# A change to a kernel

A Trainium2 kernel in raw Bass. Each change is traced through the code before it is run; then its result is given, and at the end why.

## The inputs

From the reference program:

~~~python
kernel_name = 'mk_prb_d2_jaxref_r4_c7d531'
~~~

The reference program's inputs, by name, type and shape:

~~~text
L0_attn_hidden_states: float32 [4, 1024, 256]
L0_attn_alpha: float32 [1, 1, 256]
L0_attn_fc_w: float32 [256, 256]
L0_attn_fc_b: float32 [256]
L0_attn_fc_r_w: float32 [256, 256]
L0_attn_fc_r_b: float32 [256]
L0_attn_fc_i_w: float32 [256, 256]
L0_attn_fc_i_b: float32 [256]
L0_attn_fc_gate_w: float32 [256, 256]
L0_attn_fc_gate_b: float32 [256]
L0_attn_norm_w: float32 [256]
L0_attn_norm2_w: float32 [256]
L0_attn_mlp_gate_w: float32 [768, 256]
L0_attn_mlp_gate_b: float32 [768]
L0_attn_mlp_fc_w: float32 [768, 256]
L0_attn_mlp_fc_b: float32 [768]
L0_attn_out_w: float32 [256, 768]
L0_attn_out_b: float32 [256]
L0_ffn_fast_b: float32 [16, 16]
L0_ffn_w_fc: float32 [1024, 256]
L0_ffn_w_proj: float32 [256, 1024]
L0_ffn_u: float32 [1024, 16]
L0_ffn_v: float32 [16, 256]
L0_ffn_gate: float32 []
L1_attn_norm_w: float32 [256]
L1_attn_skip_w: float32 [512, 256]
L1_attn_in_w: float32 [512, 256]
L1_attn_conv_w: float32 [512, 4]
L1_attn_conv_b: float32 [512]
L1_attn_wd1: float32 [64, 512]
L1_attn_wd2: float32 [512, 64]
L1_attn_wd2_b: float32 [512]
L1_attn_wB: float32 [16, 512]
L1_attn_wC: float32 [16, 512]
L1_attn_A_log: float32 [512, 16]
L1_attn_W_D: float32 [512]
L1_attn_out_w: float32 [256, 512]
L1_ffn_gate_w: float32 [256, 8]
L1_ffn_gate_b: float32 [8]
L1_ffn_w1: float32 [8, 256, 2048]
L1_ffn_b1: float32 [8, 2048]
L1_ffn_w2: float32 [8, 1024, 256]
L1_ffn_b2: float32 [8, 256]
~~~

## The kernel

This version passes the check below. Parts that the changes do not touch are left out, as marked.

~~~python
import math
from contextlib import ExitStack
import concourse.bass as bass
from concourse import mybir
P = 128
F32 = mybir.dt.float32
F32R = mybir.dt.float32r
BF16 = mybir.dt.bfloat16
I32 = mybir.dt.int32
U32 = mybir.dt.uint32
ALU = mybir.AluOpType
ACT = mybir.ActivationFunctionType
AX_X = mybir.AxisListType.X
NTOK = 4096
SEQ = 1024
D = 256
KD = D // P
T = 512
NCH = NTOK // T
# ... lines 20 to 24 left out
KH = HID // P
# ... lines 26 to 29 left out
BANKS = 8
# ... lines 31 to 42 left out
NE = 8
TOPK = 2
FF = 1024
KF = FF // P
NJ = NTOK // P
NPICK = TOPK * NJ
S = 256
NT = (NTOK * TOPK + NE * (S - 1)) // S
assert NT % 2 == 1
NSLOT = NT * S
TMAX = NTOK // S
# ... lines 54 to 58 left out
    first, n = {}, 1
    for name, times in steps:
        first[name] = n
# ... lines 62 to 69 left out
def layer0(nc, dram):
# ... lines 71 to 87 left out
    with ExitStack() as ctx:
        def sb(name, shape, dt=F32):
            return ctx.enter_context(nc.sbuf_tensor(name, shape, dt))
        def sem(name):
            return ctx.enter_context(nc.semaphore(name))
        bank = [ctx.enter_context(nc.psum_tensor(f"bank{i}", [P, T], F32)) for i in range(BANKS)]
# ... lines 94 to 104 left out
        brow = sb("brow", [P, D])
# ... lines 106 to 117 left out
        sp = sb("sp", [P, 3, KD])
# ... lines 119 to 146 left out
        spare = sb("spare", [P, T])
# ... lines 148 to 163 left out
        carry = sb("carry", [P, KD])
        keep = sb("keep", [P, 1])
        filled = [sem(f"filled{i}") for i in range(BANKS)]
        drained = [sem(f"drained{i}") for i in range(BANKS)]
# ... lines 168 to 174 left out
        s_zero, zero_out = sem("s_zero"), sem("zero_out")
# ... lines 176 to 182 left out
        s_ln = sem("s_ln")
# ... lines 184 to 187 left out
        s_scan = sem("s_scan")
        s_carry = sem("s_carry")
# ... lines 190 to 199 left out
        def wait_filled(eng, g, c):
            b, i = place[g]
            eng.wait_ge(filled[b], c * uses[b] + (uses[b] + i + 1))
        def wait_drained(eng, g, c):
            b, i = place[g]
            eng.wait_ge(drained[b], c * uses[b] + (uses[b] + i + 1))
# ... lines 206 to 372 left out
            def decay(c):
                for k in range(KD):
                    wait_drained(act, f"R{k}", c)
                    if k == 0:
                        act.wait_ge(s_scan, (c + 1) * KD + KD)
                    act.activation(aT[:, k], rT[:, k], ACT.Exp, scale=ca[:, k:k + 1]).then_inc(s_a, 1)
# ... lines 379 to 674 left out
        def _(pe):
# ... lines 676 to 702 left out
            def turn(g, src, k, c):
# ... lines 704 to 707 left out
            def mean_columns():
                wait_drained(pe, "R1", -1)
                pe.wait_ge(s_prepd, PREPD["half_f"] + 1)
                for m in range(KH):
                    at = m % (KH // 2) * P
                    last = mm(bank[0][:, m:m + 1], half_f[:, m // (KH // 2), at:at + P], ident[:, 0:1], start=True, stop=True)
                last.then_inc(p_prep, 1)
            def spread():
                pe.wait_ge(s_prepd, PREPD["scale_col"] + 1)
                for m in range(KH):
                    at = m % (KH // 2) * P
                    if m % (KH // 2) == 0:
                        wait_drained(pe, f"I{m // (KH // 2)}", -1)
                    last = mm(bank[1 + m // (KH // 2)][0:LR, at:at + P], scale_col[:, 1, m:m + 1].to_broadcast([P, LR]),
                              ident[:], start=True, stop=True)
                last.then_inc(p_prep, 1)
# ... lines 724 to 880 left out
E_IN = 512
KE = E_IN // P
NST = 16
DR = 64
TAPS = 4
PAD = TAPS - 1
# ... lines 887 to 889 left out
for _name, _n in (("norm_w", KD), ("conv_w", KE * TAPS), ("conv_b", KE), ("dt_b", KE), ("A_log", KE * NST),
                  ("W_D", KE)):
    V1[_name] = _at
    _at += _n
# ... lines 894 to 914 stand in the diff
        else:
            p = q + 1
        return p if 0 <= p < NCH else None
    slots = [(-2, n) for n in range(24, NU)] + [(q, n) for q in range(-1, NCH) for n in range(NU)]
    order = [(ahead[n], chunk_of(ahead[n], q)) for q, n in slots if n in ahead and chunk_of(ahead[n], q) is not None]
    order += [(g, NCH - 1) for g in ("T2", "T3", "O0", "O1")]
    turn = {key: k for k, key in enumerate(order)}
    bT = nc.dram_tensor("scratch_bT", (NCH, NST, T), F32, kind="Internal").ap()
    with ExitStack() as ctx:
        def sb(name, shape, dt=F32):
            return ctx.enter_context(nc.sbuf_tensor("m_" + name, shape, dt))
        def sem(name):
            return ctx.enter_context(nc.semaphore("m_" + name))
        y = ctx.enter_context(nc.psum_tensor("m_y", [P, SUB, HALF * P], F32))
        da = [ctx.enter_context(nc.psum_tensor(f"m_da{i}", [P, HALF, T], F32)) for i in range(NA)]
        cb = ctx.enter_context(nc.psum_tensor("m_cb", [P, T], F32))
        rb = ctx.enter_context(nc.psum_tensor("m_rb", [P, T], F32))
        dram["held"] = ExitStack()
        first = dram["held"].enter_context(nc.sbuf_tensor("m_first", [P, KE * (PAD + 2 * T) + 2 * KD * E_IN], F32))
        w_first = dram["held"].enter_context(nc.semaphore("m_w_first"))
        dram["first"], dram["w_first"] = first, w_first
        xpad = first[:, 0:KE * (PAD + 2 * T)].rearrange("p (e t) -> p e t", e=KE)
        w_si = first[:, KE * (PAD + 2 * T):].rearrange("p (k n) -> p k n", k=KD)
# ... lines 938 to 940 left out
        w_dt = sb("w_dt", [DR, E_IN])
# ... lines 942 to 946 left out
        xr = sb("xr", [P, KD, T])
        xres = xr[:].rearrange("p k t -> p (k t)").rearrange("p (s d) -> p s d", d=D)
        spare = sb("spare", [P, 4, KE, T])
        cv, ez, w, lw = spare[:, 1], spare[:, 1], spare[:, 2], spare[:, 3]
        y1 = spare[:, 0]
# ... lines 952 to 958 stand in the diff
        dr = drb[0:DR]
        brow = drb[DR:DR + 2 * NST]
        bc3 = [sb(f"bc3{h}", [3 * 2 * NST, T], BF16) for h in range(2)]
        bc2 = spare[DR:DR + 2 * NST, 1, KE - 2].bitcast(BF16)[:, 0:T]
        diag = sb("diag", [P, KE, P])
        taps = sb("taps", [P, KE * TAPS, P])
        dec0 = sb("dec0", [P, KE // HALF, NST])
        bb = sb("bb", [P, 2, NG, T])
# ... lines 967 to 973 stand in the diff
        carry = sb("carry", [P, NST, KE])
        plan = hc.rearrange("p a b t -> p (a b t)")
        used = [0]
        def part(shape, dt=F32):
            n = math.prod(shape[1:])
            at = used[0]
# ... lines 980 to 987 left out
        pick, oh, wts, ex = part([P, TOPK, NJ]), part([P, NPICK, NE]), part([P, TOPK, NJ]), part([P, 3, NJ])
        upper, ones, io_e, io_m, io_t = part([P, P]), part([P, P]), part([P, NE]), part([P, TMAX]), part([1, NT])
        tot, incl, cmp = part([P, NE, NPICK]), part([P, NE, NPICK]), part([P, NE, TMAX])
        nt, tend, base, dstf = part([P, NE]), part([P, NE]), part([P, NE]), part([P, NPICK])
        before, cmpt, texf, tex = part([P, NPICK, NE]), part([1, NT, NE]), part([1, NT]), part([1, NT], I32)
        ext = part([P, NJ, EXT])
        onesrow = ones[:, 0:NPICK]
        ps_before, ps_total = (y[:].rearrange("p s n -> p (s n)")[:, k * T:(k + 1) * T] for k in range(2))
        res_in = sem("res_in")
        vec_in, w_si_in = sem("vec_in"), sem("w_si_in")
        lg_in, s_c0, s_d, s_ex, s_mm, s_out = sem("lg_in"), sem("c0"), sem("d"), sem("ex"), sem("mm"), sem("plan_out")
        w_in, xr_in, mo_out, b_out = sem("w_in"), sem("xr_in"), sem("mo_out"), sem("b_out")
        b_in = [sem(f"b_in{i}") for i in range(2)]
# ... lines 1001 to 1014 stand in the diff
            eng.wait_ge(drained, turn[g, p] + 1)
        def conv_w(e, k):
            at = V1["conv_w"] + e * TAPS + k
            return vec[:, at:at + 1]
        def column(name, e):
            return vec[:, V1[name] + e:V1[name] + e + 1]
        def region(p, e):
            at = PAD + (p % 2) * T
            return xpad[:, e, at:at + T]
# ... lines 1024 to 1027 left out
        def _(sp):
            sp.dma_start(lg, dram["logits"]).then_inc(lg_in, 16)
            sp.dma_start(vec[:], dram["vec1"]).then_inc(vec_in, 16)
            sp.dma_start(w_si, dram["w_si"]).then_inc(w_si_in, 16)
            sp.dma_start(xr[:], dram["xrT"][0:P]).then_inc(xr_in, 16)
            for tile, src in w_loads:
                sp.dma_start(tile, src).then_inc(w_in, 16)
            def load_rows(j):
                if j >= NJ:
                    return
                if j >= 2:
                    sp.wait_ge(picks_out[j % 2], 16 * TOPK * (j // 2))
# ... lines 1040 to 1051 stand in the diff
                sp.wait_ge(s_row, p + 1)
                sp.dma_start(bT[p], brow[0:NST]).then_inc(b_out, 16)
            def load_b(G):
                p, j = G // 8, G % 4
                if p >= NCH:
                    return
                if G % 8 == 0:
                    sp.wait_ge(b_out, 16 * (p + 1))
                if G >= 2:
                    sp.wait_ge(s_bx, (G - 1) * NG)
                src = bT[p:p + 1, j * NG:(j + 1) * NG, :].to_broadcast([P, NG, T])
                sp.dma_start(bb[:, G % 2], src).then_inc(b_in[G % 2], 16)
            def store_rows(p, j):
                wait_drained(sp, f"O{j}", p)
                at = T + p * T + 2 * j * P
                sp.dma_start(dram["mo"][at:at + 2 * P, :].rearrange("(s p) d -> p s d", p=P), mo[:]).then_inc(mo_out, 16)
            sp.wait_ge(s_d, D_STEPS)
            sp.dma_start(dram["ext"], ext).then_inc(s_out, 16)
            sp.dma_start(dram["tex"], tex).then_inc(s_out, 16)
            sp.wait_ge(s_out, 32)
# ... lines 1072 to 1107 stand in the diff
                load_b(8 * q + 9)
                more_rows(32 * q + 24)
            wait_filled(sp, "CV3", NCH - 1)
            sp.wait_ge(tex0_in, 16)
            e = sp.value_load(tex0[0:1, 0:1], min_val=0, max_val=NE - 1)
            sp.dma_start(first[:, 0:2 * KD * FF].rearrange("p (k n) -> p k n", k=KD),
# ... lines 1114 to 1118 left out
            at = T + NTOK - T
            sp.dma_start(dram["mo"][at:at + 2 * P, :].rearrange("(s p) d -> p s d", p=P), mo[:]).then_inc(mo_out, 16)
            wait_drained(sp, "O1", NCH - 1)
            at = T + NTOK - 2 * P
# ... lines 1123 to 1125 left out
        def _(pool):
# ... lines 1127 to 1135 left out
            pool.affine_select(out=upper, in_=ones, compare_op=ALU.is_gt, fill=0.0, base=0, pattern=[[1, P]],
                               channel_multiplier=-1).then_inc(s_c0, 1)
            pool.iota(io_e, pattern=[[1, NE]], base=0, channel_multiplier=0,
                      allow_small_or_imprecise_dtypes=True).then_inc(s_c0, 1)
            pool.iota(io_m, pattern=[[S, TMAX]], base=0, channel_multiplier=0,
                      allow_small_or_imprecise_dtypes=True).then_inc(s_c0, 1)
            pool.iota(ext[:, :, 0].bitcast(I32), pattern=[[P, NJ]], base=T, channel_multiplier=1).then_inc(s_c0, 1)
            pool.iota(io_t, pattern=[[1, NT]], base=0, channel_multiplier=0,
                      allow_small_or_imprecise_dtypes=True).then_inc(s_c0, 1)
# ... lines 1145 to 1158 stand in the diff
                if n == 2 and q >= 1:
                    times_x(q, 1)
                if p >= NCH or p < 0:
                    return
                if n == 16:
                    pool.wait_ge(s_row, p + 1)
                    pool.wait_ge(s_hi, p + 1)
                    alone(q, n)
                    pool.tensor_tensor(bcr, brow, bc3[p % 2][DR:DR + 2 * NST], ALU.subtract).then_inc(s_res, 1)
                    pool.wait_ge(s_res, p + 1)
                if n == 19:
                    pool.wait_ge(s_mid, 2 * p + 2)
                    alone(q, n)
                    pool.tensor_tensor(bc3[p % 2][0:2 * NST], bcr, bc2, ALU.subtract).then_inc(s_low, 1)
                    pool.wait_ge(s_low, p + 1)
                if p == 0:
                    return
                if n in (24, 29):
                    j = (n - 24) // 5
                    cols = slice(HALF * j, HALF * (j + 1))
                    pool.wait_ge(s_wm, 4 * p + 2 * j + 2)
                    pool.tensor_tensor(w[:, cols], ez[:, cols], w[:, cols], ALU.subtract).then_inc(s_c, 1)
                if n in (26, 30):
# ... lines 1182 to 1188 stand in the diff
                    cols = slice(HALF * j, HALF * (j + 1))
                    pool.wait_ge(s_lw, 2 * p + j + 1)
                    pool.tensor_tensor(dl[p % 2][:, cols], lw[:, cols], dl[p % 2][:, cols], ALU.add).then_inc(s_dl, 1)
                if n == 28:
                    times_x(p, 0)
            def inputs(u):
# ... lines 1195 to 1197 left out
                if n % NG == 0:
                    G = u // NG
                    pool.wait_ge(b_in[G % 2], 16 * (G // 2 + 1))
                if u >= NB:
                    pool.wait_ge(s_scan, u - NB + 1)
# ... lines 1203 to 1210 stand in the diff
                    pool.wait_ge(rows_in[j % 2], 32 * (j // 2 + 1))
                at = k * NJ + j
                pool.indirect_dma_start(dram["rec"][:, :], bass.IndirectOffsetOnAxis(ap=dst[:, at:at + 1], axis=0),
                                        rows[:, j % 2, :], None).then_inc(picks_out[j % 2], 16)
            pool.wait_ge(s_d, D_STEPS)
            for a in range(PRE):
                spread_rows(a)
            for u in range(AHEAD):
                inputs(u)
# ... lines 1220 to 1227 stand in the diff
        @block.scalar
        def _(act):
            act.wait_ge(vec_in, 16)
            act.activation(A[:], vec[:, V1["A_log"]:V1["A_log"] + KE * NST], ACT.Exp).then_inc(s_prep, 1)
            act.wait_ge(s_id, 2)
            for e in range(KE):
                for k in range(TAPS):
                    act.activation(taps[:, e * TAPS + k], ident[:], ACT.Copy, scale=conv_w(e, k)).then_inc(s_diag, 1)
            for e in range(KE):
# ... lines 1237 to 1253 stand in the diff
            def silu(p):
                wait_drained(act, "CV3", p)
# ... lines 1256 to 1267 stand in the diff
                act.activation(bc3[p % 2][DR:DR + 2 * NST, :], rb[DR:DR + 2 * NST], ACT.Copy).then_inc(s_hi, 1)
                act.activation(dr, rb[0:DR], ACT.Copy).then_inc(drained, 1)
            def take_rest(p):
                act.wait_ge(s_res, p + 1)
                act.activation(bc2, bcr, ACT.Copy).then_inc(s_mid, 1)
                act.wait_ge(s_mid, 2 * p + 1)
                act.activation(bc3[p % 2][2 * NST:4 * NST, :], bc2, ACT.Copy).then_inc(s_mid, 1)
# ... lines 1275 to 1287 left out
            def extra(q, n):
                p = q + 1
                g = ahead.get(n - 1)
                own = None if g is None else chunk_of(g, q)
                if own is not None:
                    if g[:2] == "IN":
                        take_in(own, int(g[2:]))
                    elif g[:2] == "CV":
                        take_conv(own, int(g[2:]))
                    elif g[:2] == "SK":
                        take_skip(own, int(g[2:]))
                    elif g == "BD":
                        take_rows(own)
                    elif g[:2] == "DT":
                        take_step(own, int(g[2:]))
                    elif g[0] == "T":
# ... lines 1304 to 1311 stand in the diff
                    if n in (20, 24):
                        half = (n - 20) // 4
                        wait_drained(act, f"DT{2 * half + 1}", p)
                        both = ez[:, HALF * half:HALF * (half + 1)]
                        act.activation(both, both, ACT.Exp, scale=-1.0).then_inc(s_ez, 1)
                    if n == 24:
                        act.wait_ge(s_ez, 2 * p + 2)
                        act.activation(lw, ez, ACT.Ln, bias=1.0).then_inc(s_ln, 1)
                    if n in (21, 25):
                        half = (n - 21) // 4
                        both = slice(HALF * half, HALF * (half + 1))
                        act.wait_ge(s_ez, 2 * p + half + 1)
                        act.activation(w[:, both], ez[:, both], ACT.Identity, bias=1.0).then_inc(s_wm, 1)
                    if n in (22, 26):
                        half = (n - 22) // 4
                        both = slice(HALF * half, HALF * (half + 1))
                        act.wait_ge(s_wm, 4 * p + 2 * half + 1)
                        act.activation(w[:, both], w[:, both], ACT.Identity, bias=-1.0).then_inc(s_wm, 1)
            def decay(u):
                q, n = u // NU, u % NU
                j = n // NST
                if n % NST == 0:
                    act.wait_ge(s_dl, 2 * q + j + 1)
                    act.wait_ge(s_A, 1)
                    if q % 2 == 1:
                        if q >= 3:
                            act.wait_ge(s_fix, (q // 2 - 1) * NU + (j + 1) * NST)
                        e = HALF * j + 1
                        act.activation(dec0[:, j], A[:, e * NST:(e + 1) * NST], ACT.Exp,
                                       scale=dl[q % 2][:, e, 0:1]).then_inc(s_dec, 1)
                if u >= NA:
                    act.wait_ge(s_scan, u - NA + 1)
                for i in range(HALF):
                    e = HALF * j + i
                    at = e * NST + n % NST
                    act.activation(da[u % NA][:, i, i:T], dl[q % 2][:, e, i:T], ACT.Exp, scale=A[:, at:at + 1]).then_inc(s_exp, 1)
            def resume(u):
                q, n = u // NU, u % NU
                j = n // NST
                if q % 2 == 1:
                    act.wait_ge(s_bx, u + 1)
                    act.wait_ge(s_carry, q // 2 * NU + n + 1)
                    act.wait_ge(s_dec, q // 2 * 2 + j + 1)
                    first_in = bx[:, u % NB, 1, 0:1]
                    act.activation(first_in, carry[:, n % NST, HALF * j + 1:HALF * j + 2], ACT.Identity, bias=first_in,
                                   scale=dec0[:, j, n % NST:n % NST + 1]).then_inc(s_fix, 1)
            def keep(u):
                q, n = u // NU, u % NU
                if q % 2 == 0:
                    act.wait_ge(s_scan, u + 1)
# ... lines 1362 to 1378 stand in the diff
                keep(u)
                if u + 2 < STEPS:
                    resume(u + 2)
                extra(u // NU, u % NU)
# ... lines 1383 to 1385 left out
            wait_filled(act, "O1", NCH - 1)
            act.activation(mo2, da[0][:, 0].rearrange("p (s d) -> p s d", s=2), ACT.Copy).then_inc(drained, 1)
        @block.vector
        def _(dve):
            done = [0]
            def step(ins, wait=True):
                ins.then_inc(s_d, 1)
                done[0] += 1
                if wait:
# ... lines 1395 to 1402 stand in the diff
            dve.wait_ge(s_prep, 1)
            dve.tensor_scalar(A[:], A[:], -1.0, None, ALU.mult).then_inc(s_A, 1)
            dve.wait_ge(vec_in, 16)
            dve.wait_ge(w_si_in, 16)
            for k in range(KD):
                dve.tensor_scalar(w_si[:, k], w_si[:, k], vec[:, V1["norm_w"] + k:V1["norm_w"] + k + 1], None,
                                  ALU.mult).then_inc(s_prep, 1)
            dve.wait_ge(s_d, NJ)
# ... lines 1411 to 1439 left out
            step(dve.tensor_tensor(before, before, oh, ALU.mult))
            step(dve.tensor_reduce(dstf, before, AX_X, ALU.add))
            step(dve.tensor_copy(dst[:], dstf))
            step(dve.tensor_tensor(cmpt, io_t.rearrange("p (t o) -> p t o", o=1).to_broadcast([1, NT, NE]),
                                   over(tend[0:1, :], NT), ALU.is_ge))
            step(dve.tensor_reduce(texf, cmpt, AX_X, ALU.add))
# ... lines 1446 to 1463 stand in the diff
                if j == 1:
# ... lines 1465 to 1485 stand in the diff
                dve.wait_ge(s_cb, u + 1)
                dve.wait_ge(s_scan, u + 1)
                if u >= 4:
# ... lines 1489 to 1496 stand in the diff
                    finish(q, 0)
            finish(NCH - 1, 1)
        @block.tensor
        def _(pe):
            mm = pe.matmul
# ... lines 1502 to 1529 stand in the diff
                    e = int(g[1:])
                    pe.wait_ge(s_y1, 2 * p + e // HALF + 1)
                    for s in range(SUB):
                        last = pe.transpose(rb[:, s * P:(s + 1) * P], y1T[:, s, e % HALF * P:(e % HALF + 1) * P], ident[:])
# ... lines 1534 to 1546 stand in the diff
                    pe.wait_ge(res_in, 16 * (p + 1))
                    for s in (2 * j, 2 * j + 1):
                        at = slice((s % 2) * D, (s % 2 + 1) * D)
                        mm(to[:, at], ident[:], xres[:, s], start=(s % 2 == 0), stop=False, skip_group_check=True)
                        for e in range(KE):
                            last = mm(to[:, at], y1[:, e, s * P:(s + 1) * P], w_out[:, e],
                                      start=False, stop=(e == KE - 1 and s % 2 == 1), skip_group_check=True)
                last.then_inc(filled, 1)
            def pieces(q, n):
                if n in ahead:
                    p = chunk_of(ahead[n], q)
                    if p is not None:
                        piece(ahead[n], p)
            def spread(u):
                q, n = u // NU, u % NU
                if n == 0:
                    pe.wait_ge(s_low, q + 1)
                    pe.wait_ge(s_hi, q + 1)
                    pe.wait_ge(s_mid, 2 * q + 2)
                if u >= 1:
# ... lines 1567 to 1582 stand in the diff
                pe.wait_ge(s_hc, u + 1)
                if u + 1 < STEPS:
                    spread(u + 1)
# ... lines 1586 to 1592 stand in the diff
                            mm(y[:, s, i * P:(i + 1) * P], xs[q % 2][:, e, s * P:(s + 1) * P], diag[:, e],
                               start=(s % 2 + i == 0), stop=False, skip_group_check=True)
                for s in range(SUB):
                    for i in range(HALF):
                        last = mm(y[:, s, i * P:(i + 1) * P], hc[:, u % 4, i, s * P:(s + 1) * P], ident[:], is_transpose=True,
                                  start=False, stop=(n % NST == NST - 1 and s % 2 + i == 2), skip_group_check=True)
                last.then_inc(s_y, 1)
# ... lines 1600 to 1606 left out
SPLITS = 2 * PAIRS
def experts(nc, dram):
    with ExitStack() as ctx:
        def sb(name, shape, dt=F32):
            return ctx.enter_context(nc.sbuf_tensor("e_" + name, shape, dt))
        def sem(name):
            return ctx.enter_context(nc.semaphore("e_" + name))
# ... lines 1614 to 1621 left out
        first, w_first = dram["first"], dram["w_first"]
# ... lines 1623 to 1646 left out
        s_turn, s_xT, s_h, s_sg, s_ac, s_o, s_y = (sem("turn"), sem("xT"), sem("h"), sem("sg"), sem("ac"), sem("o"),
                                                   sem("y"))
        block = ctx.enter_context(nc.Block())
        H0, AC0, AL0, AH0, O0, WL0, Y0, X0, W0 = 2 * KF, KF, KF, KF, 2 * KF, 2 * SPLITS, 3, 2, 2
# ... lines 1651 to 1661 left out
        def piece(w, mm):
            return w[:].rearrange("p k (j n) -> p k j n", j=2)[:, :, :, 2 * mm * P:(2 * mm + 2) * P]
# ... lines 1664 to 1697 left out
        def _(sp):
# ... lines 1699 to 1704 left out
            def load_rows(t, i):
                sp.wait_ge(s_turn, t + 1)
                sp.wait_ge(s_w, t + 1)
                sp.dma_start(xg[i][:], dram["rec"][bass.ds(t * S, S), :].rearrange("(s p) d -> p s d", p=P)).then_inc(x_in[i], 16)
# ... lines 1709 to 1750 left out
        def _(act):
# ... lines 1752 to 1766 left out
            def tile(t, g, i, follows):
                act.wait_ge(b1_in[i], g * 16 + 16)
                for m in range(KF):
                    act.wait_ge(s_h, t * KF + (H0 + m + 1))
                    act.wait_ge(s_ac, t * KF + (AC0 + m - 1))
                    act.activation(sg[:, m % 2], hbank[m % HR][:, 1], ACT.Silu,
                                   bias=b1[i][:, KF + m:KF + m + 1]).then_inc(s_sg, 1)
# ... lines 1774 to 1786 left out
        def _(dve):
# ... lines 1788 to 1798 left out
            def low(t, i, mm):
# ... lines 1800 to 1802 left out
                both = slice(2 * mm, 2 * mm + 2)
# ... lines 1804 to 1953 left out
~~~

## The check

Each version is built for the chip and then run in the instruction-level simulator with its race detector on. The run must end, and the outputs must be finite and agree with the reference within bounds. A version can fail by a data race, a semaphore race, a deadlock, NaN or inf, wrong values, a read of memory that it has not written, or a refusal by the build. The simulator fills memory that was never written with NaN and refuses most reads of bytes that still belong to an earlier tile.

## Change 1, to the kernel above

~~~diff
--- before.py
+++ after.py
@@ -894,21 +894,23 @@
 NV1 = _at
 def mamba(nc, dram):
     HALF = KE // 2
-    NB = 5
+    NB = 4
+    NH = 3
     NA = 2
     NG = 4
     NU = 2 * NST
     STEPS = NCH * NU
     C0 = DR + NST
     AHEAD = 3
-    PRE = 14
-    ahead = {0: "SK0", 1: "CV0", 2: "SK1", 3: "CV1", 4: "SK2", 5: "CV2", 6: "SK3", 7: "CV3", 8: "T2", 9: "T3", 10: "O0",
-             12: "O1", 14: "BD", 16: "DT0", 18: "DT1", 20: "DT2", 22: "DT3", 24: "IN0", 25: "T0", 26: "IN1", 27: "T1",
+    PRE = 6
+    scatter_at = [u for u in range(STEPS) if u % 5 == 2 or u % 5 == 4 and u < 5 * 8][:NPICK - PRE]
+    ahead = {1: "SK0", 2: "CV0", 3: "T2", 4: "SK1", 5: "CV1", 6: "T3", 7: "SK2", 8: "CV2", 10: "SK3", 11: "CV3", 13: "O0",
+             14: "BD", 16: "DT0", 18: "DT1", 19: "O1", 21: "DT2", 22: "DT3", 24: "IN0", 25: "T0", 26: "IN1", 27: "T1",
              28: "IN2", 30: "IN3"}
     def chunk_of(g, q):
         if g[:2] == "IN":
             p = q + 2
-        elif g in ("T0", "T1"):
+        elif g in ("T0", "T1") or g[:2] == "SK":
             p = q
         elif g[0] == "O" or g in ("T2", "T3"):
             p = q - 1
@@ -952,7 +954,7 @@
         y1T = sb("y1T", [P, SUB, HALF * P])
         bcr = spare[DR:DR + 2 * NST, 1, KE - 1]
         xs = [sb(f"xs{h}", [P, KE, T]) for h in range(2)]
-        sk = [sb(f"sk{h}", [P, KE, T]) for h in range(2)]
+        sk = sb("sk", [P, KE, T])
         dl = [sb(f"dl{h}", [P, KE, T]) for h in range(2)]
         ux = sb("ux", [P, KE, T])
         drb = sb("drb", [DR + 2 * NST, T])
@@ -967,7 +969,7 @@
         work = sb("work", [P, NB + 4, HALF, T])
         bx, hc = work[:, 0:NB], work[:, NB:NB + 4]
         rows = sb("rows", [P, 2, REC])
-        hh = sb("hh", [P, 2, HALF, T])
+        hh = sb("hh", [P, NH, HALF, T])
         mo = sb("mo", [P, 2, D])
         mo2 = hh[:, 0, 0].rearrange("p (s d) -> p s d", d=D)
         dst = sb("dst", [P, NPICK], I32)
@@ -1001,14 +1003,24 @@
         rows_in, picks_out = [sem(f"rows_in{i}") for i in range(2)], [sem(f"picks_out{i}") for i in range(2)]
         s_id, s_sel, s_pad, s_prep, s_A = sem("s_id"), sem("s_sel"), sem("s_pad"), sem("s_prep"), sem("s_A")
         filled, drained = sem("filled"), sem("drained")
-        s_silu, s_dec, s_fix, s_zero = sem("s_silu"), sem("s_dec"), sem("s_fix"), sem("s_zero")
+        s_silu, s_skip, s_dec, s_fix, s_zero = sem("s_silu"), sem("s_skip"), sem("s_dec"), sem("s_fix"), sem("s_zero")
         s_row, s_ez, s_ln, s_wm, s_c, s_lw, s_dl, s_ux = (sem("s_row"), sem("s_ez"), sem("s_ln"), sem("s_wm"), sem("s_c"),
                                                          sem("s_lw"), sem("s_dl"), sem("s_ux"))
-        s_exp, s_bx, s_cb, s_scan, s_carry, s_hc, s_y = (sem("s_exp"), sem("s_bx"), sem("s_cb"), sem("s_scan"), sem("s_carry"),
+        s_relu, s_exp, s_bx, s_cb, s_scan, s_carry, s_hc, s_y = (sem("s_relu"), sem("s_exp"), sem("s_bx"), sem("s_cb"), sem("s_scan"), sem("s_carry"),
                                                          sem("s_hc"), sem("s_y"))
         s_y1, s_diag, s_hi, s_res, s_mid, s_low = (sem("s_y1"), sem("s_diag"), sem("s_hi"), sem("s_res"), sem("s_mid"),
                                                    sem("s_low"))
         block = ctx.enter_context(nc.Block())
+        halves = [da[i][:, h] for i in range(NA) for h in range(HALF)]
+        early = dict(zip(("IN0", "IN1", "IN2", "IN3", "CV0", "CV1", "CV2", "CV3", "BD", "DT0", "DT1", "DT2", "DT3"),
+                         halves + [rb[:]] + halves[0:3] + [rb[:]] + halves))
+        def bank(g, p):
+            return early[g] if p == 0 and g in early else rb[:]
+        def wait_silu(eng, p):
+            if p == 0:
+                wait_drained(eng, "CV3", 0)
+            else:
+                eng.wait_ge(s_silu, p)
         def wait_filled(eng, g, p):
             eng.wait_ge(filled, turn[g, p] + 1)
         def wait_drained(eng, g, p):
@@ -1040,12 +1052,11 @@
                 sp.dma_start(rows[:, j % 2, 0:D], dram["xn1"][j * P:(j + 1) * P, :]).then_inc(rows_in[j % 2], 16)
                 sp.dma_start(rows[:, j % 2, D:REC], dram["ext"][:, j, :]).then_inc(rows_in[j % 2], 16)
             def load_xr(p):
-                wait_filled(sp, "SK3", p - 1)
                 sp.dma_start(xr[:], dram["xrT"][p * P:(p + 1) * P]).then_inc(xr_in, 16)
             def load_res(p):
-                if p + 2 < NCH:
-                    wait_filled(sp, "SK3", p + 2)
-                if p > 0:
+                if p + 1 < NCH:
+                    wait_filled(sp, "SK3", p + 1)
+                else:
                     wait_filled(sp, "O1", p - 1)
                 sp.dma_start(xres, dram["x1p"][p * T:(p + 1) * T, :].rearrange("(s p) d -> p s d", p=P)).then_inc(res_in, 16)
             def store_b(p):
@@ -1072,36 +1083,45 @@
             sp.dma_start(tex0[:], dram["tex"][0:1, 0:1]).then_inc(tex0_in, 16)
             load_rows(0)
             load_rows(1)
+            wait_filled(sp, "IN3", 0)
             load_xr(1)
             store_b(0)
             load_b(0)
             load_b(1)
-            for j in range(2, PRE // TOPK + 1):
-                load_rows(j)
+            for j in range(2, NJ):
+                if TOPK * j < PRE or scatter_at[TOPK * j - PRE] < 8:
+                    load_rows(j)
             def more_rows(at):
-                for j in range(PRE // TOPK + 1, NJ):
-                    first = 5 * (TOPK * j - PRE) + 2
-                    if at + 8 <= first < at + 16:
+                for j in range((PRE + TOPK - 1) // TOPK, NJ):
+                    if at + 8 <= scatter_at[TOPK * j - PRE] < at + 16:
                         load_rows(j)
             for q in range(NCH):
+                if q + 1 < NCH:
+                    wait_filled(sp, "IN3", q + 1)
+                else:
+                    wait_filled(sp, "O1", q - 2)
+                load_xr(q)
                 load_b(8 * q + 2)
                 load_b(8 * q + 3)
                 more_rows(32 * q + 0)
+                load_b(8 * q + 4)
                 if q > 0:
                     load_res(q - 1)
-                load_b(8 * q + 4)
+                load_b(8 * q + 5)
                 if q > 0:
                     store_rows(q - 1, 0)
+                if q + 1 < NCH:
+                    store_b(q + 1)
+                load_b(8 * q + 6)
+                if q > 0:
                     store_rows(q - 1, 1)
                 if q + 2 < NCH:
                     if q > 0:
                         wait_filled(sp, "O1", q - 1)
+                    else:
+                        wait_filled(sp, "SK3", q)
                     load_xr(q + 2)
-                load_b(8 * q + 5)
                 more_rows(32 * q + 8)
-                if q + 1 < NCH:
-                    store_b(q + 1)
-                load_b(8 * q + 6)
                 load_b(8 * q + 7)
                 more_rows(32 * q + 16)
                 load_b(8 * q + 8)
@@ -1145,14 +1165,14 @@
             def alone(q, n):
                 if q >= 0:
                     pool.wait_ge(s_bx, min(q * NU + n + AHEAD + 1, STEPS))
-                    stores = [a // TOPK % 2 for a in range(PRE + (q * NU + n + 3) // 5)]
+                    stores = [a // TOPK % 2 for a in range(PRE + sum(v <= q * NU + n for v in scatter_at))]
                     for i in range(2):
                         if i in stores:
                             pool.wait_ge(picks_out[i], 16 * stores.count(i))
             def times_x(p, j):
                 cols = slice(HALF * j, HALF * (j + 1))
                 pool.wait_ge(s_dl, 2 * p + j + 1)
-                pool.wait_ge(s_silu, 2 * p + 1)
+                wait_silu(pool, p)
                 pool.tensor_tensor(ux[:, cols], dl[p % 2][:, cols], xs[p % 2][:, cols], ALU.mult).then_inc(s_ux, 1)
             def extra(q, n):
                 p = q + 1
@@ -1182,7 +1202,7 @@
                     j = (n - 26) // 4
                     cols = slice(HALF * j, HALF * (j + 1))
                     pool.wait_ge(s_c, 2 * p + j + 1)
-                    pool.wait_ge(s_ln, p + 1)
+                    pool.wait_ge(s_ln, p + 2)
                     pool.tensor_tensor(lw[:, cols], lw[:, cols], w[:, cols], ALU.add).then_inc(s_lw, 1)
                 if n in (27, 31):
                     j = (n - 27) // 4
@@ -1203,8 +1223,17 @@
                 cols = slice(HALF * (n // NST), HALF * (n // NST + 1))
                 slot = bb[:, (u // NG) % 2, n % NG:n % NG + 1]
                 pool.tensor_tensor(bx[:, u % NB], ux[:, cols], slot.to_broadcast([P, HALF, T]), ALU.mult).then_inc(s_bx, 1)
-            for n in range(NU):
-                extra(-1, n)
+            bcr0, bc20 = spare[DR:DR + 2 * NST, 0, KE - 1], spare[DR:DR + 2 * NST, 0, KE - 2].bitcast(BF16)[:, 0:T]
+            pool.wait_ge(s_row, 1)
+            pool.wait_ge(s_hi, 1)
+            pool.tensor_tensor(bcr0, brow, bc3[0][DR:DR + 2 * NST], ALU.subtract).then_inc(s_res, 1)
+            pool.wait_ge(s_res, 1)
+            pool.tensor_copy(bc20, bcr0).then_inc(s_mid, 1)
+            pool.wait_ge(s_mid, 1)
+            pool.tensor_copy(bc3[0][2 * NST:4 * NST], bc20).then_inc(s_mid, 1)
+            pool.wait_ge(s_mid, 2)
+            pool.tensor_tensor(bc3[0][0:2 * NST], bcr0, bc20, ALU.subtract).then_inc(s_low, 1)
+            pool.wait_ge(s_low, 1)
             def spread_rows(a):
                 j, k = a // TOPK, a % TOPK
                 if k == 0:
@@ -1220,8 +1249,8 @@
             for u in range(STEPS):
                 if u + AHEAD < STEPS:
                     inputs(u + AHEAD)
-                if u % 5 == 2 and PRE + u // 5 < NPICK:
-                    spread_rows(PRE + u // 5)
+                if u in scatter_at:
+                    spread_rows(PRE + scatter_at.index(u))
                 extra(u // NU, u % NU)
             for i in range(2):
                 pool.wait_ge(picks_out[i], 16 * NPICK // 2)
@@ -1237,17 +1266,19 @@
                 act.activation(diag[:, e], ident[:], ACT.Copy, scale=column("W_D", e)).then_inc(s_diag, 1)
             def take_in(p, e):
                 wait_filled(act, f"IN{e}", p)
-                act.activation(region(p, e), rb[:], ACT.Copy).then_inc(drained, 1)
+                act.activation(region(p, e), bank(f"IN{e}", p), ACT.Copy).then_inc(drained, 1)
             def take_conv(p, e):
                 wait_filled(act, f"CV{e}", p)
-                if p >= 1:
-                    act.wait_ge(s_dl, 2 * p)
+                act.wait_ge(s_dl, 2 * p)
                 act.activation(cv[:, e], rb[:], ACT.Identity, bias=column("conv_b", e)).then_inc(drained, 1)
+            def silu_first(e):
+                wait_filled(act, f"CV{e}", 0)
+                act.activation(xs[0][:, e], bank(f"CV{e}", 0), ACT.Silu, bias=column("conv_b", e)).then_inc(drained, 1)
             def take_skip(p, s):
                 wait_filled(act, f"SK{s}", p)
-                if p >= 2:
-                    act.wait_ge(s_y1, 2 * (p - 1))
-                act.activation(sk[p % 2][:, s], rb[:], ACT.Copy).then_inc(drained, 1)
+                if p >= 1:
+                    act.wait_ge(s_y1, 2 * p)
+                act.activation(sk[:, s], rb[:], ACT.Copy).then_inc(drained, 1)
             def take_turn(p, e):
                 wait_filled(act, f"T{e}", p)
                 act.activation(y1[:, e], rb[:], ACT.Copy).then_inc(drained, 1)
@@ -1256,12 +1287,25 @@
                 if p >= 2:
                     act.wait_ge(s_ux, 2 * (p - 1))
                 act.activation(xs[p % 2][:], cv, ACT.Silu).then_inc(s_silu, 1)
-                act.activation(sk[p % 2][:], sk[p % 2][:], ACT.Silu).then_inc(s_silu, 1)
+            def silu_skip(p):
+                wait_drained(act, "SK3", p)
+                act.activation(sk[:], sk[:], ACT.Silu).then_inc(s_skip, 1)
+            def rows_first():
+                wait_filled(act, "BD", 0)
+                act.activation(dr, rb[0:DR], ACT.Copy).then_inc(drained, 1)
+                act.activation(brow, rb[DR:DR + 2 * NST], ACT.Copy).then_inc(s_row, 1)
+                act.activation(bc3[0][DR:DR + 2 * NST, :], rb[DR:DR + 2 * NST], ACT.Copy).then_inc(s_hi, 1)
+            def step_first(half):
+                both = slice(HALF * half, HALF * (half + 1))
+                for e in range(HALF * half, HALF * (half + 1)):
+                    wait_filled(act, f"DT{e}", 0)
+                    act.activation(ez[:, e], bank(f"DT{e}", 0), ACT.Abs, bias=column("dt_b", e)).then_inc(drained, 1)
+                wait_drained(act, f"DT{HALF * (half + 1) - 1}", 0)
+                act.activation(ez[:, both], ez[:, both], ACT.Exp, scale=-1.0).then_inc(s_ez, 1)
             def take_rows(p):
                 wait_filled(act, "BD", p)
-                if p >= 1:
-                    act.wait_ge(b_out, 16 * p)
-                    act.wait_ge(s_low, p)
+                act.wait_ge(b_out, 16 * p)
+                act.wait_ge(s_low, p)
                 if p >= 2:
                     act.wait_ge(s_cb, (p - 1) * NU)
                 act.activation(brow, rb[DR:DR + 2 * NST], ACT.Copy).then_inc(s_row, 1)
@@ -1304,8 +1348,10 @@
                         take_turn(own, int(g[1:]))
                     else:
                         take_out(own, int(g[1:]))
+                if q >= 0 and n == 14:
+                    silu_skip(q)
                 if 0 <= p < NCH:
-                    if n == 10:
+                    if n == 12:
                         silu(p)
                     if n == 17:
                         take_rest(p)
@@ -1362,17 +1408,25 @@
                     if q >= 2:
                         act.wait_ge(s_scan, u - NU + 1)
                     j = n // NST
-                    act.activation(carry[:, n % NST, HALF * j:HALF * (j + 1)], hh[:, u % 2, :, T - 1], ACT.Copy).then_inc(s_carry, 1)
-            for q, n in slots[:8 + NU]:
-                if (q, n) == (-1, 27):
-                    extra(q, n)
-                    for u in range(2):
-                        decay(u)
-                    continue
-                extra(q, n)
-                if (q, n) == (-2, 28):
-                    act.wait_ge(s_d, 2 * NJ + 1)
-                    act.activation(ex[:, 1], ex[:, 0], ACT.Exp).then_inc(s_ex, 1)
+                    act.activation(carry[:, n % NST, HALF * j:HALF * (j + 1)], hh[:, u % NH, :, T - 1], ACT.Copy).then_inc(s_carry, 1)
+            for e in range(KE):
+                take_in(0, e)
+            act.wait_ge(s_d, 2 * NJ + 1)
+            act.activation(ex[:, 1], ex[:, 0], ACT.Exp).then_inc(s_ex, 1)
+            for e in range(KE):
+                silu_first(e)
+            rows_first()
+            for half in range(2):
+                step_first(half)
+            for half in range(2):
+                both = slice(HALF * half, HALF * (half + 1))
+                act.wait_ge(s_ez, half + 1)
+                act.activation(lw[:, both], ez[:, both], ACT.Ln, bias=1.0).then_inc(s_ln, 1)
+            take_in(1, 0)
+            for u in range(2):
+                decay(u)
+            for e in range(1, KE):
+                take_in(1, e)
             for u in range(STEPS):
                 if u + 2 < STEPS:
                     decay(u + 2)
@@ -1395,8 +1449,6 @@
                     dve.wait_ge(s_d, done[0])
             def over(row, k):
                 return row.rearrange("p (o n) -> p o n", o=1).to_broadcast([row.shape[0], k, row.shape[1]])
-            for i in range(NA):
-                dve.memset(da[i][:, 1, 0:1], 0.0).then_inc(s_zero, 1)
             dve.wait_ge(lg_in, 16)
             for j in range(NJ):
                 step(dve.max(m8[:, j], lg[:, j]), False)
@@ -1446,18 +1498,34 @@
             step(dve.tensor_scalar(texf, texf, float(NE - 1), None, ALU.min))
             step(dve.tensor_copy(tex, texf))
             assert done[0] == D_STEPS, done[0]
-            for j in range(2):
+            for e in range(KE):
+                wait_filled(dve, f"DT{e}", 0)
+                dve.tensor_scalar(dl[0][:, e], bank(f"DT{e}", 0), column("dt_b", e), 0.0, ALU.add, ALU.max).then_inc(s_relu, 1)
+            wait_drained(dve, "DT3", 0)
+            dve.wait_ge(s_relu, KE)
+            for i in range(NA):
+                dve.memset(da[i][:, 1, 0:1], 0.0).then_inc(s_zero, 1)
+            def below(j):
+                cols = slice(HALF * j, HALF * (j + 1))
+                dve.wait_ge(s_ez, j + 1)
+                dve.tensor_scalar(w[:, cols], ez[:, cols], 1.0, None, ALU.add).then_inc(s_wm, 1)
+                dve.wait_ge(s_wm, 2 * j + 1)
+                dve.tensor_scalar(w[:, cols], w[:, cols], -1.0, None, ALU.add).then_inc(s_wm, 1)
+            def delta_first(j):
                 cols = slice(HALF * j, HALF * (j + 1))
                 dve.wait_ge(s_wm, 2 * j + 2)
                 dve.tensor_tensor(w[:, cols], ez[:, cols], w[:, cols], ALU.subtract).then_inc(s_c, 1)
                 dve.wait_ge(s_c, j + 1)
-                dve.wait_ge(s_ln, 1)
+                dve.wait_ge(s_ln, j + 1)
                 dve.tensor_tensor(lw[:, cols], lw[:, cols], w[:, cols], ALU.add).then_inc(s_lw, 1)
                 dve.wait_ge(s_lw, j + 1)
                 dve.tensor_tensor(dl[0][:, cols], lw[:, cols], dl[0][:, cols], ALU.add).then_inc(s_dl, 1)
                 dve.wait_ge(s_dl, j + 1)
-                dve.wait_ge(s_silu, 1)
+                wait_silu(dve, 0)
                 dve.tensor_tensor(ux[:, cols], dl[0][:, cols], xs[0][:, cols], ALU.mult).then_inc(s_ux, 1)
+            below(0)
+            below(1)
+            delta_first(0)
             def finish(p, j):
                 u = p * NU + (j + 1) * NST
                 dve.wait_ge(s_y, u)
@@ -1465,21 +1533,21 @@
                     wait_filled(dve, "T1", p)
                 elif p >= 1:
                     wait_filled(dve, "T3", p - 1)
-                dve.wait_ge(s_silu, 2 * p + 2)
-                dve.tensor_tensor(y1T[:], y[:], sk[p % 2][:, :, HALF * j * P:HALF * (j + 1) * P], ALU.mult).then_inc(s_y1, 1)
+                dve.wait_ge(s_skip, p + 1)
+                dve.tensor_tensor(y1T[:], y[:], sk[:, :, HALF * j * P:HALF * (j + 1) * P], ALU.mult).then_inc(s_y1, 1)
             dve.wait_ge(s_zero, NA)
             for u in range(STEPS):
                 q, n = u // NU, u % NU
                 j = n // NST
                 dve.wait_ge(s_bx, u + 1)
-                if u >= 2:
-                    dve.wait_ge(s_hc, u - 1)
-                if u >= 2 and ((u - 2) // NU) % 2 == 0:
-                    dve.wait_ge(s_carry, (u - 2) // NU // 2 * NU + (u - 2) % NU + 1)
+                if u >= NH:
+                    dve.wait_ge(s_hc, u - NH + 1)
+                if u >= NH and ((u - NH) // NU) % 2 == 0:
+                    dve.wait_ge(s_carry, (u - NH) // NU // 2 * NU + (u - NH) % NU + 1)
                 dve.wait_ge(s_exp, (u + 1) * HALF)
                 if q % 2 == 1:
                     dve.wait_ge(s_fix, q // 2 * NU + n + 1)
-                dve.tensor_tensor_scan(hh[:, u % 2].rearrange("p i t -> p (i t)"), da[u % NA][:].rearrange("p i t -> p (i t)"),
+                dve.tensor_tensor_scan(hh[:, u % NH].rearrange("p i t -> p (i t)"), da[u % NA][:].rearrange("p i t -> p (i t)"),
                                        bx[:, u % NB].rearrange("p i t -> p (i t)"),
                                        0.0 if q % 2 == 0 else carry[:, n % NST, HALF * j:HALF * j + 1],
                                        ALU.mult, ALU.add).then_inc(s_scan, 1)
@@ -1489,8 +1557,10 @@
                     dve.wait_ge(s_y, u - 3)
                 else:
                     dve.wait_ge(s_out, 32)
-                dve.tensor_tensor(hc[:, u % 4], hh[:, u % 2],
+                dve.tensor_tensor(hc[:, u % 4], hh[:, u % NH],
                                   cb[:].rearrange("p (o t) -> p o t", o=1).to_broadcast([P, HALF, T]), ALU.mult).then_inc(s_hc, 1)
+                if u == 0:
+                    delta_first(1)
                 if n == 0 and q > 0:
                     finish(q - 1, 1)
                 if n == NST:
@@ -1502,28 +1572,29 @@
             pe.wait_ge(w_si_in, 16)
             pe.wait_ge(s_prep, 1 + KD)
             pe.wait_ge(s_id, 2)
-            pe.wait_ge(s_sel, 4)
-            pe.wait_ge(s_diag, KE * TAPS + KE)
-            pe.wait_ge(s_pad, 1)
             def piece(g, p):
                 last_out = (g, p) == ("O1", NCH - 1)
-                to = da[0][:, 0] if last_out else rb[:]
-                if turn[g, p] > 0 and not last_out:
+                to = da[0][:, 0] if last_out else bank(g, p)
+                if g[:2] == "CV" and p == 0:
+                    wait_drained(pe, f"IN{g[2:]}", 0)
+                elif (p > 0 or g not in early) and not last_out:
                     pe.wait_ge(drained, turn[g, p])
                 if g[:2] == "IN":
                     e = int(g[2:])
                     if e == 0:
-                        pe.wait_ge(xr_in, p * 16 + 16)
+                        pe.wait_ge(xr_in, 16 * max(1, 2 * p))
                     col = E_IN + e * P
                     for k in range(KD):
-                        last = mm(rb[:], w_si[:, k, col:col + P], xr[:, k], start=(k == 0), stop=(k == KD - 1))
+                        last = mm(to, w_si[:, k, col:col + P], xr[:, k], start=(k == 0), stop=(k == KD - 1))
                 elif g[:2] == "CV":
                     e = int(g[2:])
                     at = (p % 2) * T
                     for k in range(TAPS):
-                        last = mm(rb[:], taps[:, e * TAPS + k], xpad[:, e, at + k:at + k + T], start=(k == 0), stop=(k == PAD))
+                        last = mm(to, taps[:, e * TAPS + k], xpad[:, e, at + k:at + k + T], start=(k == 0), stop=(k == PAD))
                 elif g[:2] == "SK":
                     s = int(g[2:])
+                    if s == 0:
+                        pe.wait_ge(xr_in, 16 * min(2 * p + 3, 2 * NCH))
                     for k in range(KD):
                         last = mm(rb[:], xr[:, k, s * P:(s + 1) * P], w_si[:, k, 0:E_IN], start=(k == 0), stop=(k == KD - 1))
                 elif g[0] == "T":
@@ -1534,13 +1605,16 @@
                 elif g == "BD":
                     if p == 0:
                         pe.wait_ge(w_in, 16 * len(w_loads))
-                    pe.wait_ge(s_silu, 2 * p + 1)
+                    if p > 0:
+                        wait_silu(pe, p)
                     for e in range(KE):
+                        if p == 0:
+                            wait_drained(pe, f"CV{e}", 0)
                         last = mm(rb[0:DR + 2 * NST, :], w_x[:, e], xs[p % 2][:, e], start=(e == 0), stop=(e == KE - 1))
                 elif g[:2] == "DT":
                     e = int(g[2:])
                     wait_drained(pe, "BD", p)
-                    last = mm(rb[:], w_dt[:, e * P:(e + 1) * P], dr, start=True, stop=True)
+                    last = mm(to, w_dt[:, e * P:(e + 1) * P], dr, start=True, stop=True)
                 else:
                     j = int(g[1:])
                     wait_drained(pe, "T3", p)
@@ -1567,16 +1641,24 @@
                     pe.wait_ge(s_hc, u)
                 at = n % NST
                 mm(cb[:], sel[:, at:at + 1].to_broadcast([3 * 2 * NST, P]), bc3[q % 2][:], start=True, stop=True).then_inc(s_cb, 1)
-            for q, n in slots[:8 + NU]:
-                if (q, n) == (-1, 24):
-                    spread(0)
-                pieces(q, n)
-                if (q, n) == (-2, 30):
-                    pe.wait_ge(s_c0, 6)
-                    pe.wait_ge(s_d, 2 * NJ + 1 + 1 + 1)
-                    r = oh.rearrange("p a e -> p (a e)")
-                    mm(ps_before, upper, r, start=True, stop=True).then_inc(s_mm, 1)
-                    mm(ps_total, ones, r, start=True, stop=True).then_inc(s_mm, 1)
+            for e in range(KE):
+                piece(f"IN{e}", 0)
+            pe.wait_ge(s_diag, KE * TAPS)
+            pe.wait_ge(s_pad, 1)
+            piece("CV0", 0)
+            pe.wait_ge(s_c0, 6)
+            pe.wait_ge(s_d, 2 * NJ + 1 + 1 + 1)
+            r = oh.rearrange("p a e -> p (a e)")
+            mm(ps_before, upper, r, start=True, stop=True).then_inc(s_mm, 1)
+            mm(ps_total, ones, r, start=True, stop=True).then_inc(s_mm, 1)
+            for g in ("CV1", "CV2", "CV3", "BD", "DT0", "DT1", "DT2", "DT3"):
+                piece(g, 0)
+            piece("IN0", 1)
+            pe.wait_ge(s_sel, 4)
+            spread(0)
+            for e in range(1, KE):
+                piece(f"IN{e}", 1)
+            pe.wait_ge(s_diag, KE * TAPS + KE)
             for u in range(STEPS):
                 q, n = u // NU, u % NU
                 j = n // NST
@@ -1586,7 +1668,7 @@
                 if n % NST == 0:
                     if u > 0:
                         pe.wait_ge(s_y1, u // NST)
-                    pe.wait_ge(s_silu, 2 * q + 1)
+                    wait_silu(pe, q)
                     for s in range(SUB):
                         for i in range(HALF):
                             e = HALF * j + i
~~~

### Trace

1. The hunks in order, without judgement.
   - Constants: `NB` 5 to 4, new `NH = 3`, `PRE` 14 to 6, a new list `scatter_at`, a re-timed `ahead` (O1 moves from 12 to 19), and SK taken from chunk q.
   - Buffers: `sk` single, `hh` with NH slots, so SBUF shrinks by 4 + 8 - 4 = 8 KiB.
   - Semaphores and helpers: `s_skip`, `s_relu`, `bank`/`early` over the `da` halves, `wait_silu`.
   - SP: order of `load_xr`, `load_res`, `load_b`, `store_rows`, `store_b`, `more_rows`.
   - Pool: `alone`, chunk 0's bf16 split, `scatter_at` scatters.
   - ACT: chunk 0 prologue (`silu_first`, `rows_first`, `step_first`), `silu_skip`.
   - DVE: chunk 0 relu from PSUM, `below`, `delta_first`, NH indices.
   - PE: prologue order, `to` in place of `rb`, new `xr_in` counts.

2. Turns. q = -2 gives IN0..3 of chunk 0 (turns 0 to 3). q = -1 gives CV0..3 (4 to 7), BD 8, DT0..3 (9 to 12), IN of chunk 1 (13 to 16). ACT drains in that same order: four `take_in`, four `silu_first`, one in `rows_first`, four in `step_first`, then `take_in(1, ...)`. The counts agree.

3. Are the early banks reused safely? CV1..3 go to halves 0..2, and each waits for the drain of the IN with its own index, which counts the earlier IN as well. DT waits for BD drained (9), hence for all CV. IN0 of chunk 1 writes `rb` after `drained` 13, which is after ACT's later reads in `rows_first`; the Trainium skill states ScalarE's queue is strict FIFO. The PE writes close.

4. DT banks: ACT's `Abs` in `step_first` and DVE's `tensor_scalar(dl[0][:, e], bank(f"DT{e}", 0), ...)` both wait only on `filled` for the same bank. Nothing orders these two reads. The Trainium skill's PSUM page says that two engines reading one bank and quadrant at once also collide. Whether the detector reports two reads is not shown. This stays a possible fault.

5. The memset of `da[i][:, 1, 0:1]` follows `wait_drained(dve, "DT3", 0)` and `s_relu` 4. `decay(0)` waits for `s_dl` 1, which DVE raises after those memsets. Closed.

6. Counts of chunk 0: `s_ez` 2, `s_ln` 2 (Pool now waits for p + 2, so 3 at p = 1), `s_wm` 4 (ACT at p = 1 waits for 5), `s_mid` 2, `s_res` 1, `s_low` 1. `s_silu` starts at p = 1 and is waited at p. All agree.

7. `xr_in`: loads run 0, 1, 0, 2, 1, 3, 2, ... IN of chunk 1 needs 2 loads, SK of 0 needs 3, IN of 2 needs 4, SK of 1 needs 5, SK of 7 needs min(17, 16) = 16. Each names the right load. `xres` shares `xr`; `load_res(q-1)` waits for SK3 of q, and `load_xr(q+2)` for O1 of q-1. Closed.

8. `bx` with NB = 4: `inputs(u+3)` waits for `s_scan` of u, so the slot's last scan is done. `hh` with 3 slots waits for `s_hc` u - 2 and the matching carry. Closed.

9. `scatter_at`: 2, 4, 7, 9, 12, 14, ..., 37, 39 (16 entries), then 42, 47, 52, ..., 247, in all 58. The scatter index 16 at u = 42 has a = 22, an even number, so the first pick of a row falls at 42, 52, 62, ..., that is u % 10 == 2. Rows needed before u = 8 (j = 2, 3, 4) are loaded in the prologue, and their `picks_out` waits are met by a = 0..5. The windows `at + 8 <= scatter_at[...] < at + 16` cover the rest without gaps.

10. Does SP issue each row load before Pool blocks for it? In pass q, the order is: `load_b(8 * q + 5)`, `store_rows(q - 1, 0)`, `store_b(q + 1)`, `load_b(8 * q + 6)`, `store_rows(q - 1, 1)`, the wait for O1 and `load_xr(q + 2)`, then `more_rows(32 * q + 8)`. The last call loads rows first needed at n = 16 to 23. `store_rows(q - 1, 1)` begins with `wait_drained(sp, f"O{j}", p)` for O1, which sits at 19 in `ahead`; ACT takes it in `extra` at n = 20.

11. What does ACT need to reach `extra` at n = 20? Loop step u runs `decay(u + 2)`, waiting for `s_scan` of u + 1, then `resume(u + 2)`, which for odd q waits for `s_bx` of u + 3, then `extra`. Pool at loop step u has issued `inputs(u + 3)` before `spread_rows`, so a Pool blocked at u holds `s_bx` at u + 4.
   - q = 0: no `store_rows`; row 6 (u = 17) follows `load_b(6)`, which needs `s_bx` 20, met at loop step 16, and SK3. Runs.
   - q = 1: first pick at 52, n = 20. Pool holds `s_bx` 56; ACT at 52 needs 55. Runs.
   - q = 2: first pick at 82, n = 18. Pool holds `s_bx` 86; ACT at 84 needs scan 84, which needs `s_bx` 85, and `resume` skips even q. Runs.
   - q = 3: first pick at 112, n = 16. Index 30, a = 36, j = 18. Pool waits for `rows_in[0]` at 32 * 10 = 320, which needs the tenth even row load, row 18.

12. Where is row 18 loaded? `more_rows(96)` covers 104 to 111, and misses 112. `more_rows(104)` covers 112 to 119 and holds it, but comes after `store_rows(2, 1)`. That store waits for O1 of chunk 2 drained by ACT at u = 116. Pool, blocked at 112, has `s_bx` = 116. ACT at u = 114 reaches `resume(116)`, which waits for `s_bx` 117, and stops. Even without `resume`, `decay(118)` at u = 116 needs scan 116, whose `bx` Pool issues only at 113. So Pool waits for SP, SP for ACT, ACT for Pool.

13. Could another line feed row 18? The prologue loads only rows 0 to 4, those needed before u = 8, and SP is the only printed caller of `load_rows` in this kernel. The earlier SP waits in pass 3 are met: `store_b(4)` by ACT at 111, `load_b(30)` by `s_bx` 116. The cycle stands.

14. Weighing: the cycle is fixed by program order and counts, on every schedule. The two unordered reads of step 4 are earlier in time, but their report is uncertain. The forecast is a deadlock in pass q = 3.

Verdict before the run: it deadlocks (chance of passing: 4 in 100).

### Result

The version failed with a data race.

~~~text
PsumBankConflict: PSUM bank conflict (core 0): Activation READ(m_da0) and the earlier DVE READ(m_da0) both use PSUM bank 2, partitions 0-31, and nothing orders them: the earlier instruction is DVE instruction #929 and engine Activation is only synchronized with DVE instructions through #898.
Prior Instruction I-6918 : DVE TensorScalarPtr wait:S[m_filled]>=10 out=[dt.float32@m_dl0_set:[[2048, 128], [1, 512]]] in=[dt.float32@m_da0_set:[[1024, 128], [1, 512]], dt.float32@m_vec_set+22:[[94, 128], [1, 1]], 0] op0=AluOpType.add reverse0=False op1=AluOpType.max reverse1=False apply_transpose=False is_tensor_scalar_addr=False is_scalar_tensor_tensor=False is_tensor_tensor_scan=False negate_second_output=False  update:S[m_s_relu]++1
Current Instruction I-4425 : ACT Activation wait:S[m_filled]>=10 out=[dt.float32@m_spare_set+2048:[[8192, 128], [1, 512]]] in=[dt.float32@m_da0_set:[[1024, 128], [1, 512]], dt.float32@m_vec_set+22:[[94, 128], [1, 1]], 1, 0] func=ActivationFunctionType.Abs  update:S[m_drained]++1
~~~

## Trying a fix

Step 4 found it: DVE #929 reads DT0 in `m_da0`, bank 2, at `m_filled` 10, as does ACT's `Abs`; DVE must wait for `drained`. The row-load cycle of step 12 is a second fault, mended by moving `more_rows(32 * q + 8)` ahead of `store_rows(q - 1, 1)`.

~~~diff
--- before.py
+++ after.py
@@ -1114,4 +1114,5 @@
                     store_b(q + 1)
                 load_b(8 * q + 6)
+                more_rows(32 * q + 8)
                 if q > 0:
                     store_rows(q - 1, 1)
@@ -1122,5 +1123,4 @@
                         wait_filled(sp, "SK3", q)
                     load_xr(q + 2)
-                more_rows(32 * q + 8)
                 load_b(8 * q + 7)
                 more_rows(32 * q + 16)
@@ -1500,5 +1500,5 @@
             assert done[0] == D_STEPS, done[0]
             for e in range(KE):
-                wait_filled(dve, f"DT{e}", 0)
+                wait_drained(dve, f"DT{e}", 0)
                 dve.tensor_scalar(dl[0][:, e], bank(f"DT{e}", 0), column("dt_b", e), 0.0, ALU.add, ALU.max).then_inc(s_relu, 1)
             wait_drained(dve, "DT3", 0)
~~~

Each DVE read now follows ACT's `Abs` of that bank, and ACT reaches all four without needing these DVE results. At u = 112, `s_bx` 116 already releases `load_b(30)`, so row 18 is loaded; u = 242 in pass 7 is freed likewise. The moved loads wait only for earlier scatters, and no count or space changes. Left-out waits in `take_step` and `take_out`, and any further fault hidden behind the first, remain the risk. Chance of passing: 77 in 100.

The patched version passed the check.

The run confirms that the patched version passes; it was not run on a chip. The patch cures the conflict, giving up the overlap of DVE's relu with ACT's `Abs` on the same bank. DT1 to DT3 are covered by the same loop line. The moved `more_rows(32 * q + 8)` opens the recounted cycle on paper, but no run tested that hunk alone or showed the hang.

## Why change 1 failed

The Trainium skill's PSUM page decides it: two engines must not access one bank and quadrant together, reads included. It says overlapping ScalarE and VectorE reads raise `PSUM_COLLISION` and mostly return wrong data; whether these overlap on a chip was not run. Before the change, chunk 0's DT went to `rb`, and the printed DVE prologue read no DT bank. No run showed a second fault.

The trace in hindsight. Step 4 found the exact pair, then left it as "a possible fault" because "Whether the detector reports two reads is not shown". Step 14 repeated that with "their report is uncertain". The check lists a data race as a failure, and the page that step 4 cites counts read against read as a collision. Both reads wait for the same `filled` count of 10, and the message says that nothing else orders them. The pair also lies in the prologue, before u = 112, so a run-time hang there cannot be reported first.

Step 12 names the wrong place where ACT stops. Pool's `extra` at n = 16 comes after the blocked `spread_rows(36)`, so `s_res` stays at 4, and ACT stops at u = 113 at the latest, in `take_rest(4)`, which waits for `s_res` 5; it never reaches `resume(116)`. The cycle itself remains, with index 30, a = 36 and j = 18 as counted. No run showed it, since the simulator stopped earlier. In the patched version `more_rows(32 * q + 8)` stands before `store_rows(q - 1, 1)`, so row 18 is loaded before SP waits for O1.

To carry over. When a change lets a second engine access a PSUM bank that another engine also accesses in the same 32-partition quadrant, reads included, check that one access is ordered after the other's completion; a shared wait on the producing matmul does not order two readers against each other. Rank such a pair ahead of a hang that lies later in the run.
